# A change to a kernel

A Trainium2 kernel in Tile. Each change is traced through the code before it is run; then its result is given, and at the end why.

## The inputs

The reference program's inputs, by name, type and shape:

~~~text
L0_attn_x: float32 [16, 256, 128]
L0_attn_W_theta: float32 [32, 128]
L0_attn_W_phi: float32 [32, 128]
L0_attn_W_g: float32 [128, 128]
L0_ffn_w1_w: float32 [512, 128]
L0_ffn_w1_s: float32 [512]
L0_ffn_w2_w: float32 [512, 128]
L0_ffn_w2_s: float32 [512]
L0_ffn_h1_w: float32 [512, 512]
L0_ffn_h1_s: float32 [512]
L0_ffn_h2_w: float32 [512, 512]
L0_ffn_h2_s: float32 [512]
L0_ffn_w3_w: float32 [128, 512]
L0_ffn_w3_s: float32 [128]
L1_attn_W_Q: float32 [128, 128]
L1_attn_W_K: float32 [128, 128]
L1_attn_W_V: float32 [128, 128]
L1_attn_W_O: float32 [128, 128]
L1_ffn_Wr: float32 [8, 128]
L1_ffn_A: float32 [8, 64, 128]
L1_ffn_Bw: float32 [8, 128, 64]
~~~

## The kernel

This version passes the check below.

~~~python
import math
from contextlib import ExitStack
import numpy as np
import concourse.bass as bass
import concourse.tile as tile
from concourse import mybir
from concourse.masks import make_causal_mask, make_identity
from concourse._compat import with_exitstack
F32 = mybir.dt.float32
U32 = mybir.dt.uint32
AF = mybir.ActivationFunctionType
ALU = mybir.AluOpType
AX = mybir.AxisListType
PSUM = bass.MemoryType.PSUM
P = 128
B, S, D = 16, 256, 128
NT = B * S // P
GT = 4
NG = NT // GT
EG = 4
TG = GT * P
HID = 512
KC = HID // P
LAT = 32
NH, DK = 16, 8
NE, RANK = 8, 64
EPS = 1e-5
NEG = -1e30
@with_exitstack
def macaron_kernel(ctx: ExitStack, tc: tile.TileContext, a: dict, out: bass.AP):
    nc = tc.nc
    cst = ctx.enter_context(tc.tile_pool(name="cst", bufs=1))
    lnp = ctx.enter_context(tc.tile_pool(name="lnp", bufs=2))
    act = ctx.enter_context(tc.tile_pool(name="act", bufs=2))
    att = ctx.enter_context(tc.tile_pool(name="att", bufs=2))
    prb = ctx.enter_context(tc.tile_pool(name="prb", bufs=3))
    sml = ctx.enter_context(tc.tile_pool(name="sml", bufs=3))
    ps_s = ctx.enter_context(tc.tile_pool(name="ps_s", bufs=1, space=PSUM))
    ps_f = ctx.enter_context(tc.tile_pool(name="ps_f", bufs=2, space=PSUM))
    ps_m = ctx.enter_context(tc.tile_pool(name="ps_m", bufs=1, space=PSUM))
    ps_o = ctx.enter_context(tc.tile_pool(name="ps_o", bufs=1, space=PSUM))
    x = cst.tile([P, NT, D], F32, name="x")
    xd = a["x"].rearrange("(n p) d -> p n d", p=P)
    for g in range(NG):
        nc.sync.dma_start(x[:, g * GT : (g + 1) * GT, :], xd[:, g * GT : (g + 1) * GT, :])
    def load(name, shape, src, queue):
        t = cst.tile(shape, F32, name=name)
        queue.dma_start(t, src)
        return t
    w1T = load("w1T", [P, HID], a["w1T"], nc.scalar)
    w2T = load("w2T", [P, HID], a["w2T"], nc.scalar)
    s1 = load("s1", [P, KC], a["s1"], nc.gpsimd)
    s2 = load("s2", [P, KC], a["s2"], nc.gpsimd)
    g1s = load("g1s", [P, KC], a["g1s"], nc.gpsimd)
    g2s = load("g2s", [P, KC], a["g2s"], nc.gpsimd)
    h1T = load("h1T", [P, KC, HID], a["h1T"].rearrange("(k p) o -> p k o", p=P), nc.scalar)
    h2T = load("h2T", [P, KC, HID], a["h2T"].rearrange("(k p) o -> p k o", p=P), nc.scalar)
    w3s = load("w3s", [P, KC, D], a["w3T"].rearrange("(k p) o -> p k o", p=P), nc.gpsimd)
    s3 = load("s3", [P, D], a["s3"].partition_broadcast(P), nc.gpsimd)
    wthT = load("wthT", [P, LAT], a["wthT"], nc.gpsimd)
    wpgT = load("wpgT", [P, LAT + D], a["wpgT"], nc.gpsimd)
    wrT = load("wrT", [P, NE], a["wrT"], nc.gpsimd)
    ea = load("ea", [P, KC, D], a["ea"].rearrange("(c p) h -> p c h", p=P), nc.gpsimd)
    ebT = load("ebT", [P, KC, D], a["ebT"].rearrange("(c p) h -> p c h", p=P), nc.gpsimd)
    wqk = load("wqk", [P, 2, D], a["wqk"].rearrange("d (n k) -> d n k", n=2), nc.gpsimd)
    wvT = load("wvT", [P, D], a["wvT"], nc.gpsimd)
    wo = load("wo", [P, 2, D], a["wo"].rearrange("(h p) d -> p h d", p=P), nc.gpsimd)
    cosT = load("cosT", [P, S], a["cosT"], nc.gpsimd)
    sinT = load("sinT", [P, S], a["sinT"], nc.gpsimd)
    qmask = load("qmask", [P, 2], a["qmask"], nc.gpsimd)
    kmask = load("kmask", [P, 4], a["kmask"], nc.gpsimd)
    kone = load("kone", [P, 4], a["kone"], nc.gpsimd)
    mrow = load("mrow", [P, 2], a["mrow"], nc.gpsimd)
    eid = load("eid", [P, KC], a["eid"], nc.gpsimd)
    ident = cst.tile([P, P], F32, name="ident")
    make_identity(nc, ident)
    hident = cst.tile([P, P], F32, name="hident")
    nc.gpsimd.tensor_scalar(hident, ident, 0.5, None, ALU.mult)
    causal = cst.tile([P, P], F32, name="causal")
    make_causal_mask(nc, causal, NEG)
    vms, mxs = [], []
    for i in range(2):
        vm = cst.tile([P, GT, 4, 4, 32], F32, name=f"vm{i}")
        nc.gpsimd.memset(vm, 0.0)
        for j in range(4):
            o = 8 + 16 * (j % 2)
            nc.gpsimd.memset(vm.rearrange("p t r j c -> p (t r) j c")[:, :, j, o : o + DK], 1.0)
        vms.append(vm)
        mx = cst.tile([P, 2, P], F32, name=f"mx{i}")
        nc.gpsimd.memset(mx, 0.0)
        mxs.append(mx)
    mhalf = cst.tile([P, GT], F32, name="mhalf")
    nc.gpsimd.memset(mhalf, -0.5)
    for k in range(KC):
        nc.vector.scalar_tensor_tensor(w3s[:, k, :], w3s[:, k, :], 0.5, s3, ALU.mult, ALU.mult)
    nc.gpsimd.tensor_scalar(ebT, ebT, 0.5, None, ALU.mult)
    def layernorm(g):
        st = sml.tile([P, GT, 6], F32, name="st")
        mv = sml.tile([P, GT, 2], F32, name="mv")
        for t in range(GT):
            nc.vector.bn_stats(st[:, t, :], x[:, g * GT + t, :])
        for t in range(GT):
            nc.vector.bn_aggr(mv[:, t, :], st[:, t, :])
        ve = sml.tile([P, GT], F32, name="ve")
        nc.gpsimd.tensor_scalar(ve, mv[:, :, 1], EPS, None, ALU.add)
        rstd = sml.tile([P, GT], F32, name="rstd")
        nc.gpsimd.tensor_tensor(rstd, ve, mhalf, ALU.pow)
        xn = lnp.tile([P, GT, D], F32, name="xn")
        for t in range(GT):
            nc.vector.tensor_scalar(
                xn[:, t, :], x[:, g * GT + t, :], mv[:, t, 0:1], rstd[:, t : t + 1], ALU.subtract, ALU.mult
            )
        pt = ps_o.tile([P, GT, P], F32, name="po")
        for t in range(GT):
            nc.tensor.transpose(pt[:, t, :], xn[:, t, :], ident)
        xnT = lnp.tile([P, TG], F32, name="xnT", bufs=2 * EG + 1)
        nc.vector.tensor_copy(xnT, pt.rearrange("p t n -> p (t n)"))
        return xnT
    def add_residual(g, po):
        xs = x[:, g * GT : (g + 1) * GT, :]
        nc.vector.tensor_tensor(xs, xs, po, ALU.add)
    def ffn(groups, xnT, between):
        (g,) = groups
        h = act.tile([P, KC, TG], F32, name="h")
        for c in range(KC):
            pu = ps_f.tile([P, TG], F32, name="pf")
            nc.tensor.matmul(pu, w1T[:, c * P : (c + 1) * P], xnT, start=True, stop=True)
            pw = ps_f.tile([P, TG], F32, name="pf")
            nc.tensor.matmul(pw, w2T[:, c * P : (c + 1) * P], xnT, start=True, stop=True)
            sil = act.tile([P, TG], F32, name="sil")
            nc.scalar.activation(sil, pu, AF.Silu, scale=s1[:, c : c + 1])
            nc.vector.scalar_tensor_tensor(h[:, c, :], pw, s2[:, c : c + 1], sil, ALU.mult, ALU.mult)
        for w, s in ((h1T, g1s), (h2T, g2s)):
            nh = act.tile([P, KC, TG], F32, name="h")
            for c in range(KC):
                ph = ps_f.tile([P, TG], F32, name="pf")
                for k in range(KC):
                    nc.tensor.matmul(
                        ph, w[:, k, c * P : (c + 1) * P], h[:, k, :],
                        start=(k == 0), stop=(k == KC - 1),
                    )
                nc.scalar.activation(nh[:, c, :], ph, AF.Gelu, scale=s[:, c : c + 1])
            h = nh
            if w is h1T:
                between()
        po = ps_m.tile([P, GT, D], F32, name="pm")
        for t in range(GT):
            for k in range(KC):
                nc.tensor.matmul(
                    po[:, t, :], h[:, k, t * P : (t + 1) * P], w3s[:, k, :],
                    start=(k == 0), stop=(k == KC - 1),
                )
        add_residual(g, po)
    def nonlocal_attn(groups, xnT, between):
        (g,) = groups
        big = ps_s.tile([P, 4, TG], F32, name="sc")
        for t in range(GT):
            nc.tensor.matmul(
                big[:, t // 2, (t % 2) * (LAT + D) : (t % 2 + 1) * (LAT + D)],
                xnT[:, t * P : (t + 1) * P], wpgT, start=True, stop=True,
            )
        pth = ps_m.tile([P, TG], F32, name="pm")
        nc.tensor.matmul(pth[:LAT, :], wthT, xnT, start=True, stop=True)
        pg = act.tile([P, 2, 2 * (LAT + D)], F32, name="pg")
        nc.vector.tensor_copy(pg, big[:, :2, : 2 * (LAT + D)])
        th = act.tile([LAT, TG], F32, name="th")
        nc.scalar.copy(th, pth[:LAT, :])
        pm = ps_m.tile([P, 2, D], F32, name="pm")
        for b in range(2):
            for t in range(2):
                o = t * (LAT + D)
                nc.tensor.matmul(
                    pm[:LAT, b, :], pg[:, b, o : o + LAT], pg[:, b, o + LAT : o + LAT + D],
                    start=(t == 0), stop=(t == 1),
                )
        m = act.tile([LAT, 2, D], F32, name="m")
        nc.scalar.activation(m, pm[:LAT], AF.Copy, scale=1.0 / math.sqrt(D))
        between()
        po = ps_m.tile([P, GT, D], F32, name="pm")
        for t in range(GT):
            nc.tensor.matmul(po[:, t, :], th[:, t * P : (t + 1) * P], m[:, t // 2, :], start=True, stop=True)
        add_residual(g, po)
    def gates(xnTs):
        nb = 2 * len(xnTs)
        pl = ps_m.tile([P, nb, NE], F32, name="pm")
        for n, xnT in enumerate(xnTs):
            cls = act.tile([P, 2, P], F32, name="cls")
            nc.gpsimd.tensor_copy(cls, xnT.rearrange("p (b s) -> p b s", b=2)[:, :, 0:1].to_broadcast([P, 2, P]))
            for b in range(2):
                nc.tensor.matmul(pl[:, 2 * n + b, :], cls[:, b, :], wrT, start=True, stop=True)
        lg = sml.tile([P, nb, NE], F32, name="lg")
        nc.vector.tensor_copy(lg, pl)
        mx = sml.tile([P, nb, 8], F32, name="mx")
        ix = sml.tile([P, nb, 8], U32, name="ix")
        for b in range(nb):
            nc.vector.max(mx[:, b, :], lg[:, b, :])
            nc.vector.max_index(ix[:, b, :], mx[:, b, :], lg[:, b, :])
        ixf = sml.tile([P, nb, 2], F32, name="ixf")
        nc.vector.tensor_copy(ixf, ix[:, :, 0:2])
        wt = sml.tile([P, nb, 2], F32, name="wt")
        nc.vector.tensor_tensor(wt, mx[:, :, 0:2], mx[:, :, 0:1].to_broadcast([P, nb, 2]), ALU.subtract)
        ew = sml.tile([P, nb, 2], F32, name="ew")
        nc.scalar.activation(ew, wt, AF.Exp)
        sm = sml.tile([P, nb], F32, name="sm")
        nc.vector.tensor_reduce(sm, ew, AX.X, ALU.add)
        rs = sml.tile([P, nb], F32, name="rs")
        nc.vector.reciprocal(rs, sm)
        gw = sml.tile([P, nb, 2], F32, name="gw")
        nc.vector.tensor_tensor(gw, ew, rs.unsqueeze(2).to_broadcast([P, nb, 2]), ALU.mult)
        eq = sml.tile([P, nb, 2, KC], F32, name="eq")
        flat = [P, nb * 2, KC]
        nc.vector.tensor_tensor(
            eq.rearrange("p b j c -> p (b j) c"), eid.unsqueeze(1).to_broadcast(flat),
            ixf.rearrange("p b j -> p (b j)").unsqueeze(2).to_broadcast(flat), ALU.is_equal,
        )
        ge = sml.tile([P, nb, 2, KC], F32, name="ge")
        nc.vector.tensor_tensor(
            ge.rearrange("p b j c -> p (b j) c"), eq.rearrange("p b j c -> p (b j) c"),
            gw.rearrange("p b j -> p (b j)").unsqueeze(2).to_broadcast(flat), ALU.mult,
        )
        gs = sml.tile([P, nb, KC], F32, name="gs")
        nc.vector.tensor_tensor(gs, ge[:, :, 0, :], ge[:, :, 1, :], ALU.add)
        return gs
    def experts_ahead(groups):
        xnTs = [layernorm(g) for g in groups]
        return xnTs, gates(xnTs)
    def experts(groups, ready, between):
        xnTs, gs = ready
        for n, (g, xnT) in enumerate(zip(groups, xnTs)):
            gb = act.tile([P, KC, 2, D], F32, name="gb")
            for b in range(2):
                nc.gpsimd.tensor_tensor(
                    gb[:, :, b, :], ebT, gs[:, 2 * n + b, :].unsqueeze(2).to_broadcast([P, KC, D]), ALU.mult
                )
            if n == 0:
                between()
            pw = ps_m.tile([P, 2, D], F32, name="pm")
            for c in range(KC):
                nc.tensor.matmul(
                    pw.rearrange("p b d -> p (b d)"), ea[:, c, :], gb[:, c].rearrange("p b d -> p (b d)"),
                    start=(c == 0), stop=(c == KC - 1),
                )
            we = act.tile([P, 2, D], F32, name="we")
            nc.vector.tensor_tensor(we, pw, hident.unsqueeze(1).to_broadcast([P, 2, D]), ALU.add)
            po = ps_m.tile([P, GT, D], F32, name="pm")
            for t in range(GT):
                nc.tensor.matmul(po[:, t, :], xnT[:, t * P : (t + 1) * P], we[:, t // 2, :], start=True, stop=True)
            add_residual(g, po)
    def rotary(xnT, n, dst):
        pq = ps_f.tile([P, TG], F32, name="pf")
        nc.tensor.matmul(pq, wqk[:, n, :], xnT, start=True, stop=True)
        rot = []
        for i, tab in enumerate((cosT, sinT)):
            t = att.tile([P, 2, S], F32, name=f"rot{i}", bufs=1)
            nc.vector.tensor_tensor(
                t, pq.rearrange("p (b s) -> p b s", b=2), tab.unsqueeze(1).to_broadcast([P, 2, S]), ALU.mult
            )
            rot.append(t.rearrange("p b s -> p (b s)"))
        swp = att.tile([P, TG], F32, name="swp", bufs=1)
        nc.vector.stream_shuffle(swp, rot[1], [i ^ 1 for i in range(32)])
        nc.gpsimd.tensor_tensor(dst, rot[0], swp, ALU.add)
    def attention(groups, xnT, between):
        (g,) = groups
        kT = att.tile([P, TG], F32, name="kT", bufs=1)
        qT = att.tile([P, TG], F32, name="qT", bufs=1)
        rotary(xnT, 0, qT)
        rotary(xnT, 1, kT)
        pv = ps_m.tile([P, GT, D], F32, name="pm")
        for t in range(GT):
            nc.tensor.matmul(pv[:, t, :], xnT[:, t * P : (t + 1) * P], wvT, start=True, stop=True)
        vm = vms[g % 2]
        nc.scalar.copy(
            vm.rearrange("p t r (h j) (o c) -> p (t r h) (j o) c", j=2, c=DK)[:, :, 0:7:6, :],
            pv.rearrange("p t (n j c) -> p (t n) j c", j=2, c=DK),
        )
        km = att.tile([P, 4, TG], F32, name="km")
        for j in range(4):
            nc.scalar.activation(
                km[:, j, :], kT, AF.Identity, bias=kone[:, j : j + 1], scale=kmask[:, j : j + 1]
            )
        qz = att.tile([P, 2, TG], F32, name="qz")
        for v in range(2):
            nc.vector.tensor_scalar(qz[:, v, :], qT, qmask[:, v : v + 1], None, ALU.mult)
        qm = att.tile([P, 2, TG], F32, name="qm")
        def maxima(b):
            mx = mxs[(2 * g + b) % 2]
            for j in range(4):
                sc = ps_s.tile([P, 4, TG], F32, name="sc")
                for t in range(2):
                    q0 = b * S + t * P
                    for r in range(4):
                        rows = slice(32 * r, 32 * r + 32)
                        nc.tensor.matmul(
                            sc[:, r, t * P : t * P + (t + 1) * P], qz[rows, j % 2, q0 : q0 + P],
                            km[rows, j, b * S : b * S + (t + 1) * P], start=True, stop=True,
                        )
                diag = sc[:, :, : 3 * P].rearrange("p r (n k) -> p r n k", k=P)[:, :, 0::2, :]
                for t in range(2):
                    nc.vector.tensor_tensor(
                        diag[:, :, t, :], diag[:, :, t, :], causal.unsqueeze(1).to_broadcast([P, 4, P]), ALU.add
                    )
                for t in range(2):
                    o = 8 * ((j + 1) % 4)
                    nc.vector.tensor_reduce(
                        mx[:, t, :].rearrange("p (r c) -> p r c", c=32)[:, :, o],
                        sc[:, :, t * P : t * P + (t + 1) * P], AX.X, ALU.max, negate=True,
                    )
            pt = ps_m.tile([P, 2, P], F32, name="pm")
            for t in range(2):
                nc.tensor.transpose(pt[:, t, :], mx[:, t, :], ident)
            for v in range(2):
                cols = slice(b * S, b * S + S)
                nc.vector.scalar_tensor_tensor(
                    qm[:, v, cols], pt.rearrange("p t q -> p (t q)"), mrow[:, v : v + 1], qz[:, v, cols],
                    ALU.mult, ALU.add,
                )
        def softmax(b, j):
            sc = ps_s.tile([P, 4, TG], F32, name="sc")
            for t in range(2):
                k0 = b * S + t * P
                for r in range(4):
                    rows = slice(32 * r, 32 * r + 32)
                    nc.tensor.matmul(
                        sc[:, r, t * S : t * S + S - t * P], km[rows, j, k0 : k0 + P],
                        qm[rows, j % 2, k0 : b * S + S], start=True, stop=True,
                    )
            pr = prb.tile([P, 4, 3 * P], F32, name="pr")
            nc.scalar.activation(pr, sc[:, :, : 3 * P], AF.Exp)
            diag = pr.rearrange("p r (n k) -> p r n k", k=P)[:, :, 0::2, :]
            for t in range(2):
                nc.gpsimd.affine_select(
                    out=diag[:, :, t, :], in_=diag[:, :, t, :], pattern=[[0, 4], [1, P]], compare_op=ALU.is_ge,
                    fill=0.0, base=0, channel_multiplier=-1,
                )
            return pr
        def values(b, j, pr, po):
            for t in range(2):
                for r in range(4):
                    nc.tensor.matmul(
                        po[32 * r : 32 * r + 32, j // 2, t * P :], vm[:, 2 * b + t, r, j, :],
                        pr[:, r, t * S : t * S + S - t * P],
                        start=(j % 2 == 0 and t == 0), stop=(j % 2 == 1 and t == 1),
                        skip_group_check=True,
                    )
        def output(b, po):
            den = att.tile([P, 16, 32], F32, name="den", bufs=1)
            nc.vector.transpose(den.rearrange("p n c -> p (n c)"), po.rearrange("p h q -> p (h q)"))
            rec = att.tile([P, 16, 2], F32, name="rec")
            nc.vector.reciprocal(rec, den[:, :, 8::16])
            inv = att.tile([P, 2, S], F32, name="inv", bufs=1)
            nc.vector.transpose(
                inv.rearrange("p h (n c) -> p (h n) c", c=32),
                rec.unsqueeze(3).to_broadcast([P, 16, 2, 16]),
            )
            oT = att.tile([P, 2, S], F32, name="oT")
            nc.vector.tensor_tensor(oT, po, inv, ALU.mult)
            py = ps_m.tile([P, 2, D], F32, name="pm")
            for t in range(2):
                for h in range(2):
                    nc.tensor.matmul(
                        py[:, t, :], oT[:, h, t * P : (t + 1) * P], wo[:, h, :], start=(h == 0), stop=(h == 1)
                    )
            xs = x[:, g * GT + 2 * b : g * GT + 2 * b + 2, :]
            nc.vector.tensor_tensor(xs, xs, py, ALU.add)
        maxima(0)
        maxima(1)
        between()
        for b in range(2):
            po = ps_o.tile([P, 2, S], F32, name="po")
            prs = [softmax(b, 0)]
            for j in range(4):
                if j + 1 < 4:
                    prs.append(softmax(b, j + 1))
                values(b, j, prs[j], po)
            output(b, po)
    od = out.rearrange("(n p) d -> p n d", p=P)
    def one(groups):
        return layernorm(groups[0])
    singles = [[g] for g in range(NG)]
    blocks = [list(range(g, g + EG)) for g in range(0, NG, EG)]
    stages = [
        (one, ffn, singles),
        (one, nonlocal_attn, singles),
        (one, ffn, singles),
        (experts_ahead, experts, blocks),
        (one, attention, singles),
        (experts_ahead, experts, blocks),
    ]
    tasks = [(n, prepare, body, groups) for n, (prepare, body, gs) in enumerate(stages) for groups in gs]
    ready = {0: tasks[0][1](tasks[0][3])}
    for i, (n, _, body, groups) in enumerate(tasks):
        def between():
            if i + 1 < len(tasks):
                ready[i + 1] = tasks[i + 1][1](tasks[i + 1][3])
        body(groups, ready.pop(i), between)
        if n + 1 == len(stages):
            for g in groups:
                nc.sync.dma_start(od[:, g * GT : (g + 1) * GT, :], x[:, g * GT : (g + 1) * GT, :])
def _tables():
    k = np.arange(DK // 2, dtype=np.float32)
    inv_freq = np.float32(10000.0) ** (np.float32(-2.0) * k / np.float32(DK))
    ang = (np.arange(S, dtype=np.float32)[:, None] * inv_freq.astype(np.float32)).astype(np.float32)
    f = np.arange(P)
    pair = (f % DK) // 2
    cos = np.cos(ang)[:, pair].T
    sin = np.sin(ang)[:, pair].T * np.where(f % 2 == 0, 1.0, -1.0)[:, None]
    head = f[:, None] // DK % 4
    qmask = (head % 2 == np.arange(2)[None, :]) / np.sqrt(np.float32(DK))
    kmask = head == np.arange(4)[None, :]
    kone = (head == (np.arange(4)[None, :] + 1) % 4) & (f[:, None] % DK == 0)
    mrow = head % 2 != np.arange(2)[None, :]
    eid = 2 * np.arange(KC)[None, :] + f[:, None] // RANK
    made = {"cosT": cos, "sinT": sin, "qmask": qmask, "kmask": kmask, "kone": kone, "mrow": mrow, "eid": eid}
    return {n: np.ascontiguousarray(v, dtype=np.float32) for n, v in made.items()}
def _by_half(w):
    out = np.zeros((2, 4, 2, 2, DK, D), np.float32)
    out[:, :, :, 0] = w.reshape(4, 2, 2, DK, D).transpose(1, 0, 2, 3, 4)
    return out.reshape(2 * P, D)
def _layout(i):
    cols = lambda s: s.reshape(KC, P).T
    qT, kT = i["L1_attn_W_Q"].T, i["L1_attn_W_K"].T
    return {
        "x": i["L0_attn_x"].reshape(B * S, D),
        "w1T": i["L0_ffn_w1_w"].T,
        "w2T": i["L0_ffn_w2_w"].T,
        "s1": cols(i["L0_ffn_w1_s"]),
        "s2": cols(i["L0_ffn_w2_s"]),
        "g1s": cols(i["L0_ffn_h1_s"]),
        "g2s": cols(i["L0_ffn_h2_s"]),
        "h1T": i["L0_ffn_h1_w"].T,
        "h2T": i["L0_ffn_h2_w"].T,
        "w3T": i["L0_ffn_w3_w"].T,
        "s3": i["L0_ffn_w3_s"],
        "wthT": i["L0_attn_W_theta"].T,
        "wpgT": np.concatenate([i["L0_attn_W_phi"].T, i["L0_attn_W_g"].T], axis=1),
        "wrT": i["L1_ffn_Wr"].T,
        "ea": i["L1_ffn_A"].reshape(NE * RANK, D),
        "ebT": i["L1_ffn_Bw"].transpose(0, 2, 1).reshape(NE * RANK, D),
        "wqk": np.concatenate([qT, kT], axis=1),
        "wvT": i["L1_attn_W_V"].T,
        "wo": _by_half(i["L1_attn_W_O"].T),
    }
def kernel(**inputs):
    import concourse.bacc as bacc
    from concourse.bass_utils import run_bass_kernel_spmd
    nc = bacc.Bacc("TRN2", target_bir_lowering=False, num_devices=1)
    arrays, aps = {}, {}
    laid = {**_layout({k: np.asarray(v) for k, v in inputs.items()}), **_tables()}
    for name, v in laid.items():
        v = np.ascontiguousarray(v)
        arrays[f"in_{name}_dram"] = v
        aps[name] = nc.dram_tensor(
            f"in_{name}_dram", v.shape, mybir.dt.from_np(v.dtype), kind="ExternalInput"
        ).ap()
    out = nc.dram_tensor("out_0_dram", (B * S, D), F32, kind="ExternalOutput").ap()
    with tile.TileContext(nc) as tc:
        macaron_kernel(tc, aps, out)
    r = run_bass_kernel_spmd(nc, [arrays], core_ids=[0])
    return r.results[0]["out_0_dram"].reshape(B, S, D)
~~~

## The check

Each version is built for the chip and then run in the instruction-level simulator with its race detector on. The run must end, and the outputs must be finite and agree with the reference within bounds. A version can fail by a data race, a semaphore race, a deadlock, NaN or inf, wrong values, a read of memory that it has not written, or a refusal by the build. The simulator fills memory that was never written with NaN and refuses most reads of bytes that still belong to an earlier tile. Tile gives a tile its slot at its first write; tiles of one tag take their slots in the order in which the code first writes them, while other ready work may be reordered; a deadlock over slots is found when the kernel is built. The race detector takes semaphore waits and drains, with what follows from them, as order. Queue order serves between TensorE's matmuls and transposes, except in the row-tile case below; on another engine it does not order a compute instruction's write after an earlier compute instruction's read, whatever the distance. It also counts as data races, when nothing orders them, two engines on one PSUM bank and 32-partition quadrant, reads included; two matmuls from different row tiles of one tiling mode into one bank and quadrant; and two Pool instructions in which different Q7 cores both read or both write the same 16 partitions, the cores being counted from each operand's start partition. A wait on an engine's compute instruction covers its earlier compute instructions. Most reads of SBUF or PSUM bytes last written under another tensor's name are refused, padding included.

## Change 1, to the kernel above

~~~diff
--- before.py
+++ after.py
@@ -17,7 +17,6 @@
 NT = B * S // P
 GT = 4
 NG = NT // GT
-EG = 4
 TG = GT * P
 HID = 512
 KC = HID // P
@@ -57,8 +56,9 @@
     h2T = load("h2T", [P, KC, HID], a["h2T"].rearrange("(k p) o -> p k o", p=P), nc.scalar)
     w3s = load("w3s", [P, KC, D], a["w3T"].rearrange("(k p) o -> p k o", p=P), nc.gpsimd)
     s3 = load("s3", [P, D], a["s3"].partition_broadcast(P), nc.gpsimd)
-    wthT = load("wthT", [P, LAT], a["wthT"], nc.gpsimd)
-    wpgT = load("wpgT", [P, LAT + D], a["wpgT"], nc.gpsimd)
+    wth = load("wth", [LAT, D], a["wth"], nc.gpsimd)
+    wph = load("wph", [LAT, D], a["wph"], nc.gpsimd)
+    wgT = load("wgT", [P, D], a["wgT"], nc.gpsimd)
     wrT = load("wrT", [P, NE], a["wrT"], nc.gpsimd)
     ea = load("ea", [P, KC, D], a["ea"].rearrange("(c p) h -> p c h", p=P), nc.gpsimd)
     ebT = load("ebT", [P, KC, D], a["ebT"].rearrange("(c p) h -> p c h", p=P), nc.gpsimd)
@@ -94,7 +94,11 @@
     for k in range(KC):
         nc.vector.scalar_tensor_tensor(w3s[:, k, :], w3s[:, k, :], 0.5, s3, ALU.mult, ALU.mult)
     nc.gpsimd.tensor_scalar(ebT, ebT, 0.5, None, ALU.mult)
-    def layernorm(g):
+    pn = ps_m.tile([P, D], F32, name="pm")
+    nc.tensor.matmul(pn, wph, wth, start=True, stop=True)
+    pht = cst.tile([P, D], F32, name="pht")
+    nc.vector.tensor_scalar(pht, pn, 1.0 / math.sqrt(D), None, ALU.mult)
+    def normed(g):
         st = sml.tile([P, GT, 6], F32, name="st")
         mv = sml.tile([P, GT, 2], F32, name="mv")
         for t in range(GT):
@@ -110,17 +114,25 @@
             nc.vector.tensor_scalar(
                 xn[:, t, :], x[:, g * GT + t, :], mv[:, t, 0:1], rstd[:, t : t + 1], ALU.subtract, ALU.mult
             )
-        pt = ps_o.tile([P, GT, P], F32, name="po")
+        return xn
+    def by_feature(xn):
+        pt = ps_m.tile([P, GT, P], F32, name="pm")
         for t in range(GT):
             nc.tensor.transpose(pt[:, t, :], xn[:, t, :], ident)
-        xnT = lnp.tile([P, TG], F32, name="xnT", bufs=2 * EG + 1)
+        xnT = lnp.tile([P, TG], F32, name="xnT", bufs=5)
         nc.vector.tensor_copy(xnT, pt.rearrange("p t n -> p (t n)"))
         return xnT
     def add_residual(g, po):
         xs = x[:, g * GT : (g + 1) * GT, :]
         nc.vector.tensor_tensor(xs, xs, po, ALU.add)
-    def ffn(groups, xnT, between):
-        (g,) = groups
+    xnTs = {}
+    def ahead(g):
+        xn = normed(g)
+        yield
+        xnTs[g] = by_feature(xn)
+        yield
+    def ffn(g):
+        xnT = xnTs.pop(g)
         h = act.tile([P, KC, TG], F32, name="h")
         for c in range(KC):
             pu = ps_f.tile([P, TG], F32, name="pf")
@@ -130,6 +142,7 @@
             sil = act.tile([P, TG], F32, name="sil")
             nc.scalar.activation(sil, pu, AF.Silu, scale=s1[:, c : c + 1])
             nc.vector.scalar_tensor_tensor(h[:, c, :], pw, s2[:, c : c + 1], sil, ALU.mult, ALU.mult)
+            yield
         for w, s in ((h1T, g1s), (h2T, g2s)):
             nh = act.tile([P, KC, TG], F32, name="h")
             for c in range(KC):
@@ -140,54 +153,53 @@
                         start=(k == 0), stop=(k == KC - 1),
                     )
                 nc.scalar.activation(nh[:, c, :], ph, AF.Gelu, scale=s[:, c : c + 1])
+                yield
             h = nh
-            if w is h1T:
-                between()
-        po = ps_m.tile([P, GT, D], F32, name="pm")
+        po = ps_f.tile([P, TG], F32, name="pf")
         for t in range(GT):
             for k in range(KC):
                 nc.tensor.matmul(
-                    po[:, t, :], h[:, k, t * P : (t + 1) * P], w3s[:, k, :],
+                    po[:, t * P : (t + 1) * P], h[:, k, t * P : (t + 1) * P], w3s[:, k, :],
                     start=(k == 0), stop=(k == KC - 1),
                 )
+            if t == GT - 1:
+                add_residual(g, po.rearrange("p (t d) -> p t d", d=D))
+            yield
+    def nonlocal_attn(g):
+        xn = normed(g)
+        yield
+        xnT = by_feature(xn)
+        yield
+        def product(lhs, rhs, name):
+            pp = ps_m.tile([P, 2, D], F32, name="pm")
+            for b in range(2):
+                if name == "gram":
+                    for t in range(2):
+                        n = 2 * b + t
+                        nc.tensor.matmul(pp[:, b, :], xn[:, n, :], xn[:, n, :], start=(t == 0), stop=(t == 1))
+                else:
+                    nc.tensor.matmul(pp[:, b, :], lhs[:, b, :], rhs, start=True, stop=True)
+            m = act.tile([P, 2, D], F32, name=name)
+            nc.vector.tensor_copy(m, pp)
+            return m
+        gram = product(None, None, "gram")
+        yield
+        m = product(gram, pht, "gph")
+        yield
+        m = product(m, wgT, "eff")
+        yield
+        po = ps_m.tile([P, GT, D], F32, name="pm")
+        for t in range(GT):
+            nc.tensor.matmul(po[:, t, :], xnT[:, t * P : (t + 1) * P], m[:, t // 2, :], start=True, stop=True)
         add_residual(g, po)
-    def nonlocal_attn(groups, xnT, between):
-        (g,) = groups
-        big = ps_s.tile([P, 4, TG], F32, name="sc")
-        for t in range(GT):
-            nc.tensor.matmul(
-                big[:, t // 2, (t % 2) * (LAT + D) : (t % 2 + 1) * (LAT + D)],
-                xnT[:, t * P : (t + 1) * P], wpgT, start=True, stop=True,
-            )
-        pth = ps_m.tile([P, TG], F32, name="pm")
-        nc.tensor.matmul(pth[:LAT, :], wthT, xnT, start=True, stop=True)
-        pg = act.tile([P, 2, 2 * (LAT + D)], F32, name="pg")
-        nc.vector.tensor_copy(pg, big[:, :2, : 2 * (LAT + D)])
-        th = act.tile([LAT, TG], F32, name="th")
-        nc.scalar.copy(th, pth[:LAT, :])
-        pm = ps_m.tile([P, 2, D], F32, name="pm")
+        yield
+    def gates(xnT):
+        nb = 2
+        pl = ps_m.tile([P, nb, NE], F32, name="pm")
+        cls = act.tile([P, 2, P], F32, name="cls")
+        nc.gpsimd.tensor_copy(cls, xnT.rearrange("p (b s) -> p b s", b=2)[:, :, 0:1].to_broadcast([P, 2, P]))
         for b in range(2):
-            for t in range(2):
-                o = t * (LAT + D)
-                nc.tensor.matmul(
-                    pm[:LAT, b, :], pg[:, b, o : o + LAT], pg[:, b, o + LAT : o + LAT + D],
-                    start=(t == 0), stop=(t == 1),
-                )
-        m = act.tile([LAT, 2, D], F32, name="m")
-        nc.scalar.activation(m, pm[:LAT], AF.Copy, scale=1.0 / math.sqrt(D))
-        between()
-        po = ps_m.tile([P, GT, D], F32, name="pm")
-        for t in range(GT):
-            nc.tensor.matmul(po[:, t, :], th[:, t * P : (t + 1) * P], m[:, t // 2, :], start=True, stop=True)
-        add_residual(g, po)
-    def gates(xnTs):
-        nb = 2 * len(xnTs)
-        pl = ps_m.tile([P, nb, NE], F32, name="pm")
-        for n, xnT in enumerate(xnTs):
-            cls = act.tile([P, 2, P], F32, name="cls")
-            nc.gpsimd.tensor_copy(cls, xnT.rearrange("p (b s) -> p b s", b=2)[:, :, 0:1].to_broadcast([P, 2, P]))
-            for b in range(2):
-                nc.tensor.matmul(pl[:, 2 * n + b, :], cls[:, b, :], wrT, start=True, stop=True)
+            nc.tensor.matmul(pl[:, b, :], cls[:, b, :], wrT, start=True, stop=True)
         lg = sml.tile([P, nb, NE], F32, name="lg")
         nc.vector.tensor_copy(lg, pl)
         mx = sml.tile([P, nb, 8], F32, name="mx")
@@ -221,31 +233,32 @@
         gs = sml.tile([P, nb, KC], F32, name="gs")
         nc.vector.tensor_tensor(gs, ge[:, :, 0, :], ge[:, :, 1, :], ALU.add)
         return gs
-    def experts_ahead(groups):
-        xnTs = [layernorm(g) for g in groups]
-        return xnTs, gates(xnTs)
-    def experts(groups, ready, between):
-        xnTs, gs = ready
-        for n, (g, xnT) in enumerate(zip(groups, xnTs)):
-            gb = act.tile([P, KC, 2, D], F32, name="gb")
-            for b in range(2):
-                nc.gpsimd.tensor_tensor(
-                    gb[:, :, b, :], ebT, gs[:, 2 * n + b, :].unsqueeze(2).to_broadcast([P, KC, D]), ALU.mult
-                )
-            if n == 0:
-                between()
-            pw = ps_m.tile([P, 2, D], F32, name="pm")
-            for c in range(KC):
-                nc.tensor.matmul(
-                    pw.rearrange("p b d -> p (b d)"), ea[:, c, :], gb[:, c].rearrange("p b d -> p (b d)"),
-                    start=(c == 0), stop=(c == KC - 1),
-                )
-            we = act.tile([P, 2, D], F32, name="we")
-            nc.vector.tensor_tensor(we, pw, hident.unsqueeze(1).to_broadcast([P, 2, D]), ALU.add)
-            po = ps_m.tile([P, GT, D], F32, name="pm")
-            for t in range(GT):
-                nc.tensor.matmul(po[:, t, :], xnT[:, t * P : (t + 1) * P], we[:, t // 2, :], start=True, stop=True)
-            add_residual(g, po)
+    def experts(g):
+        xn = normed(g)
+        yield
+        xnT = by_feature(xn)
+        yield
+        gs = gates(xnT)
+        gb = act.tile([P, KC, 2, D], F32, name="gb")
+        for b in range(2):
+            nc.gpsimd.tensor_tensor(
+                gb[:, :, b, :], ebT, gs[:, b, :].unsqueeze(2).to_broadcast([P, KC, D]), ALU.mult
+            )
+        yield
+        pw = ps_m.tile([P, 2, D], F32, name="pm")
+        for c in range(KC):
+            nc.tensor.matmul(
+                pw.rearrange("p b d -> p (b d)"), ea[:, c, :], gb[:, c].rearrange("p b d -> p (b d)"),
+                start=(c == 0), stop=(c == KC - 1),
+            )
+        we = act.tile([P, 2, D], F32, name="we")
+        nc.vector.tensor_tensor(we, pw, hident.unsqueeze(1).to_broadcast([P, 2, D]), ALU.add)
+        yield
+        po = ps_m.tile([P, GT, D], F32, name="pm")
+        for t in range(GT):
+            nc.tensor.matmul(po[:, t, :], xnT[:, t * P : (t + 1) * P], we[:, t // 2, :], start=True, stop=True)
+        add_residual(g, po)
+        yield
     def rotary(xnT, n, dst):
         pq = ps_f.tile([P, TG], F32, name="pf")
         nc.tensor.matmul(pq, wqk[:, n, :], xnT, start=True, stop=True)
@@ -259,12 +272,17 @@
         swp = att.tile([P, TG], F32, name="swp", bufs=1)
         nc.vector.stream_shuffle(swp, rot[1], [i ^ 1 for i in range(32)])
         nc.gpsimd.tensor_tensor(dst, rot[0], swp, ALU.add)
-    def attention(groups, xnT, between):
-        (g,) = groups
+    def attention(g):
+        xn = normed(g)
+        yield
+        xnT = by_feature(xn)
+        yield
         kT = att.tile([P, TG], F32, name="kT", bufs=1)
         qT = att.tile([P, TG], F32, name="qT", bufs=1)
         rotary(xnT, 0, qT)
+        yield
         rotary(xnT, 1, kT)
+        yield
         pv = ps_m.tile([P, GT, D], F32, name="pm")
         for t in range(GT):
             nc.tensor.matmul(pv[:, t, :], xnT[:, t * P : (t + 1) * P], wvT, start=True, stop=True)
@@ -282,6 +300,7 @@
         for v in range(2):
             nc.vector.tensor_scalar(qz[:, v, :], qT, qmask[:, v : v + 1], None, ALU.mult)
         qm = att.tile([P, 2, TG], F32, name="qm")
+        yield
         def maxima(b):
             mx = mxs[(2 * g + b) % 2]
             for j in range(4):
@@ -305,6 +324,7 @@
                         mx[:, t, :].rearrange("p (r c) -> p r c", c=32)[:, :, o],
                         sc[:, :, t * P : t * P + (t + 1) * P], AX.X, ALU.max, negate=True,
                     )
+                yield
             pt = ps_m.tile([P, 2, P], F32, name="pm")
             for t in range(2):
                 nc.tensor.transpose(pt[:, t, :], mx[:, t, :], ident)
@@ -362,40 +382,79 @@
                     )
             xs = x[:, g * GT + 2 * b : g * GT + 2 * b + 2, :]
             nc.vector.tensor_tensor(xs, xs, py, ALU.add)
-        maxima(0)
-        maxima(1)
-        between()
         for b in range(2):
+            yield from maxima(b)
             po = ps_o.tile([P, 2, S], F32, name="po")
-            prs = [softmax(b, 0)]
+            pr = softmax(b, 0)
+            yield
             for j in range(4):
-                if j + 1 < 4:
-                    prs.append(softmax(b, j + 1))
-                values(b, j, prs[j], po)
+                nxt = softmax(b, j + 1) if j + 1 < 4 else None
+                values(b, j, pr, po)
+                pr = nxt
+                if nxt is not None:
+                    yield
+            yield
             output(b, po)
+            yield
     od = out.rearrange("(n p) d -> p n d", p=P)
-    def one(groups):
-        return layernorm(groups[0])
-    singles = [[g] for g in range(NG)]
-    blocks = [list(range(g, g + EG)) for g in range(0, NG, EG)]
-    stages = [
-        (one, ffn, singles),
-        (one, nonlocal_attn, singles),
-        (one, ffn, singles),
-        (experts_ahead, experts, blocks),
-        (one, attention, singles),
-        (experts_ahead, experts, blocks),
-    ]
-    tasks = [(n, prepare, body, groups) for n, (prepare, body, gs) in enumerate(stages) for groups in gs]
-    ready = {0: tasks[0][1](tasks[0][3])}
-    for i, (n, _, body, groups) in enumerate(tasks):
-        def between():
-            if i + 1 < len(tasks):
-                ready[i + 1] = tasks[i + 1][1](tasks[i + 1][3])
-        body(groups, ready.pop(i), between)
-        if n + 1 == len(stages):
-            for g in groups:
-                nc.sync.dma_start(od[:, g * GT : (g + 1) * GT, :], x[:, g * GT : (g + 1) * GT, :])
+    def store(g):
+        nc.sync.dma_start(od[:, g * GT : (g + 1) * GT, :], x[:, g * GT : (g + 1) * GT, :])
+        yield
+    def chain(*parts):
+        for p in parts:
+            yield from p
+    slots = [(0, 0), (0, 1)]
+    for g in range(NG - 1):
+        slots += ([(0, g + 2)] if g + 2 < NG else []) + [(1, g)]
+    slots = [(0, 0), (0, 1)] + [p for g in range(NG) for p in ([(1, g)] + ([(0, g + 2)] if g + 2 < NG else []))]
+    place = {p: i for i, p in enumerate(slots)}
+    def run(gen, n=1):
+        for _ in range(n):
+            if next(gen, 0) == 0:
+                return
+    plan = [[[] for _ in range(16)] for _ in range(len(slots))]
+    tail = []
+    def at(slot, pos, gen, n=1):
+        while pos >= 16:
+            slot, pos = slot + 1, pos - 16
+        if slot < len(slots):
+            plan[slot][pos].append((gen, n))
+        else:
+            tail.append((16 * slot + pos, gen, n))
+    for g in range(NG):
+        first, second = place[0, g], place[1, g]
+        if first > 0:
+            a1 = ahead(g)
+            at(first - 1, 4, a1)
+            at(first - 1, 6, a1)
+        nl = nonlocal_attn(g)
+        for i, p in enumerate((1, 3, 4, 5, 6, 7)):
+            at(first + 1, p, nl)
+        a2 = ahead(g)
+        at(first + 1, 9, a2)
+        at(first + 1, 11, a2)
+        ex = experts(g)
+        for p in (0, 1, 2, 3, 4):
+            at(second + 1, p, ex)
+        an = attention(g)
+        late = 6 if g == NG - 1 else 0
+        for p in (5, 6, 6, 7, 7, 8, 9, 10, 11):
+            at(second + 1, p, an)
+        for p in (12, 13, 14, 15, 16, 17, 20, 21, 22, 23, 28, 29, 30, 31, 32, 33):
+            at(second + 1, late + p, an)
+        e2 = chain(experts(g), store(g))
+        for p in (35, 36, 37, 38, 39, 39):
+            at(second + 1, late + p, e2)
+    first = ahead(0)
+    run(first, 2)
+    for i, (_, g) in enumerate(slots):
+        f = ffn(g)
+        for pos in range(16):
+            run(f)
+            for gen, n in plan[i][pos]:
+                run(gen, n)
+    for _, gen, n in sorted(tail, key=lambda e: e[0]):
+        run(gen, n)
 def _tables():
     k = np.arange(DK // 2, dtype=np.float32)
     inv_freq = np.float32(10000.0) ** (np.float32(-2.0) * k / np.float32(DK))
@@ -431,8 +490,9 @@
         "h2T": i["L0_ffn_h2_w"].T,
         "w3T": i["L0_ffn_w3_w"].T,
         "s3": i["L0_ffn_w3_s"],
-        "wthT": i["L0_attn_W_theta"].T,
-        "wpgT": np.concatenate([i["L0_attn_W_phi"].T, i["L0_attn_W_g"].T], axis=1),
+        "wth": i["L0_attn_W_theta"],
+        "wph": i["L0_attn_W_phi"],
+        "wgT": i["L0_attn_W_g"].T,
         "wrT": i["L1_ffn_Wr"].T,
         "ea": i["L1_ffn_A"].reshape(NE * RANK, D),
         "ebT": i["L1_ffn_Bw"].transpose(0, 2, 1).reshape(NE * RANK, D),
~~~

### Trace

1. The hunks in order.
   - `EG` goes. Loads `wthT` and `wpgT` become `wth`, `wph` [32,128] and `wgT` [128,128].
   - Setup adds `pn` (tag `pm`) and `pht` (cst).
   - `layernorm` splits into `normed` and `by_feature`. The transpose target moves from `po` to `pm`, and `xnT` goes from 9 slots to 5.
   - `ahead`, `ffn`, `nonlocal_attn`, `experts` and `attention` become generators.
   - The output product of `ffn` moves from `pm` to `pf`.
   - The non-local block uses `gram`, `gph` and `eff` (act, 2 slots each) and no longer uses `sc`, `pg`, `th` or `m`.
   - `gates` handles one group, nb = 2.
   - `maxima` yields. The prefetch list `prs` becomes `pr`/`nxt`.
   - The driver becomes `slots`, `plan`, `tail`. `_layout` feeds the new names.

2. Names and inputs. `wth`, `wph` and `wgT` are all in `_layout`. No line left uses `EG`, `wthT` or `wpgT`. `W_theta.T` was loaded as [128,32], so `W_theta` itself is [32,128] and matches `[LAT, D]`.

3. Is the non-local algebra the same? Before: xn·Wthᵀ·(Wph·xnᵀ·xn·Wgᵀ)/√D. Now `matmul(pn, wph, wth)` gives Wphᵀ·Wth, scaled by 1/√D into `pht`. `gram` sums t = 0,1 into G per batch. `gph` = Gᵀ·pht = G·Wphᵀ·Wth/√D. `eff` = gphᵀ·wgT = Wthᵀ·Wph·G·Wgᵀ/√D. The last product, xnTᵀ·eff, equals the old expression. The batch index `m[:, t // 2, :]` matches gram's `n = 2 * b + t`. Only fp32 rounding differs.

4. Accumulation flags. In `gram`, b=0 runs start and stop before b=1 starts. The second start clears the bank's bits but not its data, as the Trainium skill's PSUM page states, and group b=0 is already finished. In `ffn`, the four t groups in one `pf` bank are likewise sequential, although yields lie between them; nothing else writes that tile.

5. Space. PSUM: `sc` 4 banks, `pf` 2, `pm` 1, `po` 1, total 8 as before. SBUF: xnT loses 8 KiB; act loses 2×(2560+2048+1024) bytes and gains 6 KiB; cst gains about 1.3 KiB. The net is a decrease.

6. Yield counts. `ffn`: 4 + 8 + 4 = 16 against 16 positions. `nonlocal_attn`: 6 against (1,3,4,5,6,7). `experts`: 5 against 5; with `store`, 6 against 6. `attention`: 5 before the loop. Per b there are 4 in maxima, 1 after the first softmax, 3 in the j loop, 1 after it and 1 after output, which is 10. Total 25 against 9 + 16. A yield gives None, and `None == 0` is false, so `run` does not stop early.

7. Slots. NG = 8. The final list gives place[0,g] = 0,1,3,5,7,9,11,13 and place[1,g] = 2,4,6,8,10,12,14,15; 16 slots.

8. Order on `x` for one group.
   - g=0: ffn in slot 0, non-local in slot 1 at 1..7, `a2` in slot 1 at 9 and 11, ffn again in slot 2. Experts run in slot 3 at 0..4, attention from slot 3 pos 5 to relative 33, e2 from 35.
   - g=3: ffn slot 5, non-local slot 6, second ffn slot 8, experts slot 9.
   - g=7: ffn 13, non-local 14, second ffn 15. Experts, attention and e2 go to `tail`, with attention ending at relative 39 and e2 starting at 41.
   - Every stage reads after its predecessor's residual in program order. `xnTs[g]` is popped at pos 0 of the ffn before the second `ahead` stores it again.

9. Can a live `xn` (2 slots) be blocked? Even slot: non-local writes at 1 and last reads at 4; `a1` writes at 4 and reads at 6; `a2` uses 9 and 11. Odd slot: experts 0–1, e2 of the previous group 3–4, attention 5–6. At most two are live.

10. `xnT` with 5 slots. The longest life is `a2`: even slot pos 11 to the next even slot pos 3, where ffn's fourth c reads it. After it come experts at 1, e2 at 4, attention at 6 and the next non-local at 3: four tiles. The fifth, `a1` at 6, follows the last read. Even strict rotation works.

11. Tag `pm` has one slot. Does any yield divide a `pm` tile's write from its last read? `by_feature`, each `product`, `gates`, `pw`→`we`, `po`→`add_residual`, `pv`→`vm`, `pt`→`qm` and `py`→`xs` each finish inside one segment. `maxima`'s last yield comes before `pt`. No overlap exists.

12. Tag `pf`. The ffn output tile lives over positions 12..15. Rotary allocates only at relative 6 and 7, where ffn segments finish their own tiles. For g=7 rotary is in the tail. So none is caught behind the live output tile.

13. Tag `po` and overlapping attentions. Normally attention g ends at 33 and g+1 starts at 37. Groups 6 and 7 are only one slot apart. Relative to slot 15, group 6 holds `po` over 12–17 and 28–33. Group 7 normalises at 21, does rotary at 22–23, maxima b=0 at 24–27, and first writes `po` at 34. Close, but disjoint.
    - `mxs`: group 6 b=1 uses index 1, written 20–23 and transposed at 28; group 7 b=0 uses index 0.
    - `vms`: indices 0 and 1.
    - `km`, `qz`, `qm`: two slots, two groups. `kT` and `qT` are last read in group 6's fifth segment, long before 22.
    - `sc` is written and consumed within each segment. `pr` has at most two live out of 3.

14. act tags. `h` has at most two live, as only one ffn runs at a time. `gb` and `we` of ex are used at 2–3 and 3–4, those of e2 at 5–6 and 6–7. `gram`, `gph` and `eff` each pass to the next position. `gs` is consumed in its own segment.

15. Row tiles. Scores still put row group r in bank r of `sc`. The removed `big` was the only full-height writer there. The K=32 matmul into `pn` is followed in that bank only after DVE reads `pn` for `pht`, since `pm` has one slot. No two row tiles meet in one bank.

16. Operands. Copies from PSUM are on VectorE; GpSimd touches only SBUF (`mv`, `xnT`, `gs`, `ebT`). All outputs stay within 512 fp32 columns. Shared constants `x`, `vms` and `mxs` are accessed in code order, which Tile tracks.

17. Weighing. No certain fault was found. The riskiest spot is the interleave of attention 6 and 7 over the single `po` slot, closed by `late = 6 if g == NG - 1 else 0`, which puts group 7's first write at 34 after the output at 33. A smaller risk is fp32 reassociation tipping a router choice. The forecast is that the version passes.

Verdict before the run: it passes the check (chance of passing: 88 in 100).

### Result

The version passed the check. It also gave the right result on a Trainium2 chip.

## Why change 1 passed

A near version deadlocked:

~~~text
DeadlockException: Deadlock detected!
Tile po_6217 (needed by I-6265, InstMatmult from kernel.py::359) is waiting for a slot of tag 'po' (without tag= or offset=, a tile's tag is its name) of pool 'ps_o' (bufs=1); all of that tag's slots are held by po_6198.
Tile sc_6336 (needed by I-6337, InstMatmult from kernel.py::343) is waiting for a slot of tag 'sc' (without tag= or offset=, a tile's tag is its name) of pool 'ps_s' (bufs=1); all of that tag's slots are held by sc_6315.
[cut]
~~~

From that version to this one:

~~~diff
--- before.py
+++ after.py
@@ -438,9 +438,12 @@
             at(second + 1, p, ex)
         an = attention(g)
-        for p in (5, 6, 6, 7, 7, 8, 9, 10, 11, 12, 13, 14, 15, 16, 17, 20, 21, 22, 23, 28, 29, 30, 31, 32, 33):
+        late = 6 if g == NG - 1 else 0
+        for p in (5, 6, 6, 7, 7, 8, 9, 10, 11):
             at(second + 1, p, an)
+        for p in (12, 13, 14, 15, 16, 17, 20, 21, 22, 23, 28, 29, 30, 31, 32, 33):
+            at(second + 1, late + p, an)
         e2 = chain(experts(g), store(g))
         for p in (35, 36, 37, 38, 39, 39):
-            at(second + 1, p, e2)
+            at(second + 1, late + p, e2)
     first = ahead(0)
     run(first, 2)
~~~

The schedule could most easily have broken where the attentions of groups 6 and 7 overlap, because `ps_o` has `bufs=1` for tag `po`. A `po` tile takes its slot at its first write, the first matmul of `values(b, 0, ...)`, and is last read in `output`.

`place[1, 6]` is 14 and `place[1, 7]` is 15, so group 7 runs 16 positions behind group 6. Earlier neighbours are 32 apart. In group 6's positions, group 6 writes its second `po` from 29 and reads it in `output` at 33.

Without `late`, group 7 would begin `values` for its first `po` at 13 + 16 = 29 and reach `output` at 33. Both would claim the single slot before either is drained. The near version's message says this: `po_6217` waits while `po_6198` holds the slot. That these belong to groups 7 and 6 is likely, since the message names no group. The `sc` line is likely a consequence of the same blockage.

With `late = 6 if g == NG - 1 else 0`, group 7's first `po` write moves to 35, after 33. Its first nine segments keep their places and touch no `po`.

The rule is that one-slot tiles of a tag must be drained before the next is first written, where draining the old one would otherwise come to wait for work held up behind the next. It comes from the checker's stated slot rules and the message.

The trace in hindsight. Step 13 decided it, naming groups 6 and 7 over the one `po` slot, and step 17 the `late` line.

Step 13 is off in its numbers: "Group 6 holds `po` over 12–17 and 28–33" should read 13–17 and 29–33, because 12 and 28 run `softmax(b, 0)` but no `values`. "first writes `po` at 34" should be 35, since 12 + 6 + 16 = 34 is the softmax and `values` follows. Step 17 repeats "group 7's first write at 34". The order against 33 is unaffected. Step 16 is wrong that copies from PSUM are on VectorE: `attention` copies `pv` into `vm` with `nc.scalar.copy`, on ScalarE, which may read PSUM, so its conclusion stands.

The result settles the router doubt of step 17 for the test's inputs.

To carry over. When generators are interleaved by a position table, compute for each one-slot tag the position of first write and last read in neighbouring groups. Include the last pair, whose spacing may differ from the rest.
